# A change to a kernel

A Trainium2 kernel in raw Bass. Each change is traced through the code before it is run; then its result is given, and at the end why.

## The inputs

The reference program's inputs, by name, type and shape:

~~~text
x: float32 [3125, 64]
src: int32 [100000]
dst: int32 [100000]
edge_type_100: int32 [100000]
L0_gnn_W1: float32 [64, 64]
L0_gnn_b1: float32 [64]
L0_gnn_g1: float32 [64]
L0_gnn_be1: float32 [64]
L0_gnn_rm1: float32 [64]
L0_gnn_rv1: float32 [64]
L0_gnn_W2: float32 [64, 64]
L0_gnn_b2: float32 [64]
L0_gnn_g2: float32 [64]
L0_gnn_be2: float32 [64]
L0_gnn_rm2: float32 [64]
L0_gnn_rv2: float32 [64]
L1_gnn_W1: float32 [128, 128]
L1_gnn_b1: float32 [128]
L1_gnn_W2: float32 [128, 64]
L1_gnn_b2: float32 [64]
L2_gnn_init_rel: float32 [100, 64]
L2_gnn_c1_w_in: float32 [64, 128]
L2_gnn_c1_w_out: float32 [64, 128]
L2_gnn_c1_w_loop: float32 [64, 128]
L2_gnn_c1_w_rel: float32 [64, 128]
L2_gnn_c1_loop_rel: float32 [1, 64]
L2_gnn_c1_bias: float32 [128]
L2_gnn_c1_gamma: float32 [128]
L2_gnn_c1_beta: float32 [128]
L2_gnn_c2_w_in: float32 [128, 64]
L2_gnn_c2_w_out: float32 [128, 64]
L2_gnn_c2_w_loop: float32 [128, 64]
L2_gnn_c2_w_rel: float32 [128, 64]
L2_gnn_c2_loop_rel: float32 [1, 128]
L2_gnn_c2_bias: float32 [64]
L2_gnn_c2_gamma: float32 [64]
L2_gnn_c2_beta: float32 [64]
L3_gnn_W: float32 [64, 64]
L3_gnn_b: float32 [64]
L3_gnn_gamma: float32 [64]
L3_gnn_beta: float32 [64]
~~~

## The kernel

This version passes the check below. Parts that the changes do not touch are left out, as marked.

~~~python
from contextlib import ExitStack
import numpy as np
import concourse.bass as bass
from concourse import mybir
F32 = mybir.dt.float32
BF16 = mybir.dt.bfloat16
I32 = mybir.dt.int32
I16 = mybir.dt.int16
U16 = mybir.dt.uint16
ALU = mybir.AluOpType
ACT = mybir.ActivationFunctionType
AX = mybir.AxisListType
# ... lines 13 to 19 left out
HC = 392
COLS = 2 * HC
# ... lines 22 to 101 left out
        self.sem = ctx.enter_context(nc.semaphore(name))
# ... lines 103 to 115 left out
def gnn_stack(nc, a, out):
    ctx = ExitStack()
    with ctx:
        used = {}
        def sb(name, shape, dt, c=ctx):
            used[name] = used.get(name, 0) + 1
            if used[name] > 1:
                name = f"{name}_{used[name]}"
            return c.enter_context(nc.sbuf_tensor(name, shape, dt))
        def signal(name):
            return Signal(ctx, nc, name)
        psum = ctx.enter_context(nc.psum_tensor("psum", [P, 8 * BANK], F32))
        load = signal("load")
        store = signal("store")
        vec = signal("vec")
        act_step = signal("act_step")
        pe_step = signal("pe_step")
        pool_step = signal("pool_step")
        passed = signal("passed")
        joined = signal("joined")
        whole = ExitStack()
        running = []
        joins = [0]
        away = []
        class Stage:
            def __init__(self, block):
                self.vector, self.scalar, self.tensor, self.sync = block.vector, block.scalar, block.tensor, block.sync
                self.block = block
            def gpsimd(self, part):
                ended = joins[0]
                def begin(pool):
                    if ended:
                        pool.wait_ge(joined.sem, ended)
                    part(pool)
                self.block.gpsimd(begin)
            def __enter__(self):
                return self
            def __exit__(self, *_):
                here = [on for name, on in (("vector", self.vector), ("scalar", self.scalar), ("tensor", self.tensor),
                                            ("sync", self.sync)) if name not in away]
                joins[0] += len(here)
                def join(eng):
                    eng.drain()
                    eng.sem_inc(joined.sem, 1)
                    eng.wait_ge(joined.sem, joins[0])
                for on in here:
                    on(join)
                return False
        def leave():
            away.append("sync")
        def come_back():
            away.remove("sync")
            running[0].sync(lambda sp: sp.wait_ge(joined.sem, joins[0]))
        def together():
            return Stage(running[0]) if running else nc.Block()
        rec_d = [nc.dram_tensor(f"sorted_edges{h}", [SLOTS + 2 * UNUSED, 4], I16, kind="Internal").ap() for h in range(2)]
        typ_d = nc.dram_tensor("sorted_types", [TILES + 2 * GROUP, P], BF16, kind="Internal").ap()
        adj_d = nc.dram_tensor("adj_saved", [LO, BLOCKS * NODES], BF16, kind="Internal").ap()
        left_d = nc.dram_tensor("adj_left", [LO, BLOCKS * PITCH], BF16, kind="Internal").ap()
        table_d = {d: nc.dram_tensor(f"gather_table{d}", [2 * NODES, d], F32, kind="Internal").ap()
                   for d in (64, 128)}
        cst = sb("cst", [P, 3 * P + 8 + BLOCKS + NQ + 2], F32)
        ident, before = cst[:, 0:P], cst[:, P:2 * P]
        kept_slots = cst[:, P:P + 2 * (BLOCKS + 1)].rearrange("p (h b) -> p h b", h=2)
        iota = cst[:, 2 * P:3 * P]
        part = cst[:, 3 * P + 2:3 * P + 3]
        kvals = cst[:, 3 * P + 8:3 * P + 8 + BLOCKS]
        quad_end = cst[:, 3 * P + 8 + BLOCKS:3 * P + 8 + BLOCKS + NQ]
        first_node = cst[:, 3 * P + 8 + BLOCKS + NQ:]
        deg_half = sb("deg_half", [LO, BUCKETS], F32)
        deg_in = sb("deg_in", [LO, BLOCKS], F32)
        ones_f = sb("ones_f", [P, P], F32)
        one_col = cst[:, 3 * P + 3:3 * P + 4]
        extra_i = sb("extra_i", [1, 1], I32)
        x_room = sb("x", [P, BLOCKS * D], F32)
        nat_lo, nat_key = x_room[:, 0:QUAD * NQ], x_room[:, QUAD * NQ:2 * QUAD * NQ]
        x = x_room[0:LO, 0:BLOCKS * D].rearrange("p (s d) -> p s d", s=BLOCKS)
        dinv = sb("dinv", [LO, BLOCKS], F32)
        dinv_half = sb("dinv_half", [LO, BLOCKS, 2], F32)
        fwd1 = sb("fwd1", [D, D], F32)
# ... lines 196 to 202 stand in the diff
        ranked = signal("ranked")
        def send_records(first, past):
            @running[0].gpsimd
            def _(pool):
                for c in range(first, past):
# ... lines 208 to 216 stand in the diff
            dst_i = sb("dst_i", [P, COLS], I32, sort)
            typ_i = sb("typ_i", [P, COLS], I32, sort)
            src_f = sb("src_f", [P, COLS], F32, sort)
            key = sb("key", [P, COLS], F32, sort)
            tmp = sb("tmp", [P, COLS], F32, sort)
            run = sb("run", [P, COLS], F32, sort)
            runs = sb("runs", [P, RUNS, HC], F32, sort)
            picked = sb("picked", [P, 2, BLOCKS, HC], F32, sort)
            sq_key = sb("sq_key", [P, RUNS, HC], F32, sort)
            rank = sb("rank", [P, COLS], F32, sort)
            mask = sb("mask", [P, COLS], F32, sort)
            cnt = sb("cnt", [P, 2, BLOCKS], F32, sort)
            base = sb("base", [P, 2, BLOCKS], F32, sort)
            empty = sb("empty", [P, HT, 4], I16, sort)
            slot_of = sb("slot_of", [P, 2, BLOCKS + 1], F32, sort)
            nat_src_i = sb("nat_src_i", [QUADS, 2, QE], I32, sort)
            nat_dst_i = sb("nat_dst_i", [QUADS, 2, QE], I32, sort)
            n_src, n_dst, n_row, n_rem, n_neg, n_lo, n_key = (
                sb(n, [QUADS, 2, QE], F32, sort) for n in ("n_src", "n_dst", "n_row", "n_rem", "n_neg", "n_lo", "n_key"))
            n_row_i = sb("n_row_i", [QUADS, 2, QE], I32, sort)
            n_blk = sb("n_blk", [QUADS, 2, QE], F32, sort)
            past_it = sb("past_it", [QUADS, 2, 2], F32, sort)
            too_wide = sb("too_wide", [QUADS, 1], F32, sort)
            base_diag = sb("base_diag", [QUADS, 2, QUADS, 2], F32, sort)
            nat_made, nat_turned, nat_kept = signal("nat_made"), signal("nat_turned"), signal("nat_kept")
            ends_made, ends_spread = signal("ends_made"), signal("ends_spread")
            keys_made, key_squared, ranking = signal("keys_made"), signal("key_squared"), signal("ranking")
            picked_in = [signal(f"picked{h}") for h in range(2)]
            keys_summed = [signal(f"keys_summed{h}") for h in range(2)]
            bases_made = signal("bases_made")
            with together() as block:
                @block.vector
                def _(dve):
                    link = Chain(dve, vec)
                    for t, v in ((src_i, -1), (dst_i, -1), (typ_i, 0), (nat_src_i, -1), (nat_dst_i, -1)):
                        link(nc.vector.memset(t[:], v))
                    link(nc.vector.memset(empty[:, :, 0], -1))
                    link(nc.vector.memset(empty[:, :, 1], 0))
                    link(nc.vector.memset(empty[:, :, 2], P - 1))
                    link(nc.vector.memset(empty[:, :, 3], 0))
                    link(nc.vector.memset(rank[:], 0.0))
                    link(nc.vector.memset(ones_f[:], 1.0))
                    link.close()
            with together() as block:
                @block.sync
                def _(sp):
                    sp.dma_start(cst[:], a["const_small"]).then_inc(load.sem, 16)
                    n = 1
                    for t, name in ((src_i, "src"), (dst_i, "dst"), (typ_i, "edge_type_100")):
                        for h in range(2):
                            at = a[name][h * HALF:(h + 1) * HALF]
                            full = at[0:(P - 1) * HC].rearrange("(p c) -> p c", c=HC)
                            rest = at[(P - 1) * HC:HALF].rearrange("(p c) -> p c", p=1)
                            for rows in (slice(0, EVEN), slice(EVEN, P - 1)):
                                sp.dma_start(t[rows, h * HC:(h + 1) * HC], full[rows, :]).then_inc(load.sem, 16)
                            sp.dma_start(t[P - 1:P, h * HC:h * HC + LAST], rest).then_inc(load.sem, 16)
                            n += 3
                    for t, name in ((nat_src_i, "src"), (nat_dst_i, "dst")):
                        for h in range(2):
                            at = a[name][h * HALF:(h + 1) * HALF]
                            full = at[0:(QUADS - 1) * QE].rearrange("(p c) -> p c", c=QE)
                            rest = at[(QUADS - 1) * QE:HALF].rearrange("(p c) -> p c", p=1)
                            for rows in (slice(0, QUADS - 2), slice(QUADS - 2, QUADS - 1)):
                                sp.dma_start(t[rows, h, :], full[rows, :]).then_inc(load.sem, 16)
                            sp.dma_start(t[QUADS - 1:QUADS, h, 0:QLAST], rest).then_inc(load.sem, 16)
                            n += 3
                    for h in range(2):
                        sp.dma_start(rec_d[h][0:SLOTS, :].rearrange("(p t) w -> p (t w)", p=P),
                                     empty[:].rearrange("p t w -> p (t w)")).then_inc(store.sem, 16)
                    sp.wait_ge(load.sem, load.base + 16 * n)
                    load.base += 16 * n
                    store.base += 32
            running.append(whole.enter_context(nc.Block()))
            send_records(0, FIRST_SENT)
            with together() as block:
                @block.vector
                def _(dve):
                    link = Chain(dve, vec)
                    v = nc.vector
                    def divide(n, block):
# ... lines 297 to 309 left out
                    for h in range(2):
                        at = slice(h * HC, (h + 1) * HC)
                        link(v.tensor_scalar(rec[:, at, 1], dst_i[:, at], float(h * NODES), None, ALU.add))
                        link(v.memset(rec[:, at, 3], 0))
                    link(v.tensor_copy(rec[:, :, 2], typ_i[:]))
                    link(v.tensor_copy(rec[:, :, 0], src_i[:]))
# ... lines 316 to 409 left out
                def _(act):
                    act.wait_ge(keys_made.sem, 1)
                    for k in range(BLOCKS + 1):
                        if k < BLOCKS:
                            if k >= RUNS:
                                act.wait_ge(picked_in[1].sem, k - RUNS + 1)
                            nc.scalar.activation(sq_key[:, k % RUNS, :], key[:, HC:COLS], ACT.Square, bias=kvals[:, k:k + 1],
# ... lines 417 to 447 left out
        send_records(FIRST_SENT, COLS)
# ... lines 449 to 1388 left out
                            if g >= BEHIND:
                                for j in spans_with(g - BEHIND):
                                    if j % MANY == 0:
                                        buckets = load_buckets(j * GROUP)
                                    add_group(j, buckets)
                        link.close()
                    @block.tensor
                    def _(pe):
                        def relations(g):
                            pe.wait_ge(oh_t_made.sem, g + 1 + oh_t_made.base)
                            if g >= RELS_KEPT:
                                pe.wait_ge(mult_done.sem, g - RELS_KEPT + 1 + mult_done.base)
                            for k in range(GROUP):
                                for s in range(3):
                                    mm = nc.tensor.matmul(ps_rel[g % RELS_KEPT][:, k * RS:k * RS + W],
                                                          oh_t[g % (AHEAD + 1)][:, k * P:(k + 1) * P],
                                                          rel_parts[:, s, :], start=(s == 0), stop=(s == 2))
                            return mm
                        for g in range(early):
                            mm = relations(g)
                        mm.then_inc(rel_done.sem, 1)
                        regs = [[pe.alloc_register(f"tile{d}_{u}_{k}") for k in range(MANY * GROUP)] for u in range(2)]
                        def load_tiles(g):
                            of = regs[g // MANY % 2]
                            pe.load(of, tile_r[0:1, g * GROUP:(g + MANY) * GROUP])
                            return [pe.snap(r, min_val=0, max_val=KEPT - 1) for r in of]
                        for g in range(GROUPS):
                            if g + early < GROUPS:
                                relations(g + early)
                            pe.wait_ge(prod_done.sem, g + 1 + prod_done.base)
                            for j in spans_with(g):
                                if j % MANY == 0:
                                    tiles = load_tiles(j)
                                pe.wait_ge(oh_s_made.sem, j + 1 + oh_s_made.base)
                                if j > BEHIND:
                                    pe.wait_ge(sums_added.sem, j - BEHIND + sums_added.base)
                                for k in range(GROUP):
                                    mm = nc.tensor.matmul(ps_out[j % (BEHIND + 1)][:, k * d:(k + 1) * d], oh_s[j % OH_S][:, k, :],
                                                          prod[:, bass.ds(tiles[j % MANY * GROUP + k] * d, d)], start=True, stop=True)
                                mm.then_inc(group_done.sem, 1)
            for s in (mult_done, oh_t_made, prod_done):
                s.base += GROUPS
            for s in (oh_s_made, squared, group_done, sums_added):
                s.base += SPAN_GROUPS
            rel_done.base += 1
            for u in range(DEEP):
                gathered[u].base += 16 * GROUP * len(range(u, GROUPS, DEEP))
            for u in range(RING):
                typed[u].base += 16 * len(range(u, GROUPS, RING))
        def small_products(jobs):
            with together() as block:
                @block.tensor
                def _(pe):
                    for j, (to, lhs, rhs, turned_, first) in enumerate(jobs):
                        k, m = to.shape
                        where = psum[first:first + k, j * BANK:j * BANK + m]
                        mm = nc.tensor.transpose(where, lhs, rhs) if turned_ else \
                            nc.tensor.matmul(where, lhs, rhs, start=True, stop=True)
                        mm.then_inc(pe_step.sem, 1)
                @block.vector
                def _(dve):
                    link = Chain(dve, vec)
                    for j, (to, _, _, _, first) in enumerate(jobs):
                        k, m = to.shape
                        dve.wait_ge(pe_step.sem, pe_step.base + j + 1)
                        link(nc.vector.tensor_copy(to, psum[first:first + k, j * BANK:j * BANK + m]))
                    link.close()
            pe_step.base += len(jobs)
        feats_turned, feat_made, spectra_made, scaled = (
            signal(n) for n in ("feats_turned", "feat_made", "spectra_made", "scaled"))
        records_in, types_cast, typed_in, typed_out = (
            signal(n) for n in ("records_in", "types_cast", "types_in", "types_out"))
        def make_tables(n, d, feat, fwd, make_feat):
            with ExitStack() as c3:
                sc = [sb(f"scaled{n}_{hf}", [LO, BLOCKS, d], F32, c3) for hf in range(2)]
                if n == 1:
                    rec_s = sb("rec_s", [P, 2, HT, 4], I16, c3)
                    typ_f = sb("typ_f", [P, 2, HT], F32, c3)
                    typ_t = sb("typ_t", [CH, 2 * NCH, P], BF16, c3)
                with together() as block:
# ... lines 1469 to 1475 stand in the diff
                                               ).then_inc(records_in.sem, 16)
                    @block.tensor
                    def _(pe):
                        for c in range(CHUNKS + 1):
                            if n == 1 and c < CHUNKS:
                                first, w, blocks = chunk(c)
                                if c >= 2:
                                    pe.wait_ge(feat_made.sem, c - 1 + feat_made.base)
                                for j, b in enumerate(blocks):
                                    mm = nc.tensor.transpose(psum[0:d, c % 2 * BANK + j * LO:c % 2 * BANK + (j + 1) * LO],
                                                             x[:, b, :], ident[0:LO, 0:LO])
                                mm.then_inc(feats_turned.sem, 1)
                            if c >= 1:
                                k = c - 1
                                first, w, blocks = chunk(k)
                                pe.wait_ge(feat_made.sem, k + 1 + feat_made.base)
                                if k >= 4:
                                    pe.wait_ge(scaled.sem, 2 * (k - 3) + scaled.base)
                                for j, b in enumerate(blocks):
                                    mm = nc.tensor.matmul(psum[0:LO, (4 + k % 4) * BANK + j * d:(4 + k % 4) * BANK + (j + 1) * d],
                                                          feat[:, b * LO:(b + 1) * LO], fwd, start=True, stop=True)
                                mm.then_inc(spectra_made.sem, 1)
                        if n == 1:
                            pe.wait_ge(scaled.sem, 2 * CHUNKS + scaled.base)
                            pe.wait_ge(types_cast.sem, 1)
                            for at in range(2 * NCH):
                                nc.tensor.transpose(psum[0:CH, at * BANK:at * BANK + P],
                                                    typ_f[:, at // NCH, at % NCH * CH:(at % NCH + 1) * CH],
                                                    ident).then_inc(typed_in.sem, 1)
                    @block.scalar
                    def _(act):
                        for c in range(CHUNKS):
                            first, w, blocks = chunk(c)
                            if n == 1:
                                act.wait_ge(feats_turned.sem, c + 1)
                            make_feat(first, w, psum[0:d, c % 2 * BANK:c % 2 * BANK + w]).then_inc(feat_made.sem, 1)
                        if n == 1:
                            for at in range(2 * NCH):
                                act.wait_ge(typed_in.sem, at + 1)
                                nc.scalar.copy(typ_t[:, at, :], psum[0:CH, at * BANK:at * BANK + P]).then_inc(typed_out.sem, 1)
                    @block.vector
                    def _(dve):
                        v = nc.vector
                        for c in range(CHUNKS):
                            first, w, blocks = chunk(c)
                            at = slice(blocks[0], blocks[-1] + 1)
                            dve.wait_ge(spectra_made.sem, c + 1 + spectra_made.base)
                            for hf in range(2):
                                v.tensor_tensor(sc[hf][:, at, :],
                                                psum[0:LO, (4 + c % 4) * BANK:(4 + c % 4) * BANK + len(blocks) * d].rearrange("p (b f) -> p b f", f=d),
                                                over_blocks(dinv_half[:, at, hf], len(blocks), d), ALU.mult).then_inc(scaled.sem, 1)
                        if n == 1:
                            link = Chain(dve, vec)
                            dve.wait_ge(records_in.sem, 32)
                            v.tensor_copy(typ_f[:], rec_s[:, :, :, 2]).then_inc(types_cast.sem, 1)
                            link(v.tensor_copy(gidx_s[:, 0:TILES].rearrange("p (h t) -> p h t", h=2), rec_s[:, :, :, 1]))
                            link(v.tensor_copy(src_s[:].rearrange("p (h t) -> p h t", h=2), rec_s[:, :, :, 0]))
                            link.close()
                    @block.sync
                    def _(sp):
                        for c in range(CHUNKS):
                            first, w, blocks = chunk(c)
                            at = slice(blocks[0], blocks[-1] + 1)
                            for hf in range(2):
                                sp.wait_ge(scaled.sem, 2 * c + hf + 1 + scaled.base)
                                for rows in ROWS:
                                    sp.dma_start(table_d[d][hf * NODES + first:hf * NODES + first + w, :].rearrange("(b p) f -> p b f", p=LO)[rows, :, :],
                                                 sc[hf][rows, at, :]).then_inc(store.sem, 16)
                        if n == 1:
                            for half in range(2):
                                sp.wait_ge(typed_out.sem, (half + 1) * NCH)
                                sp.dma_start(typ_d[half * HT:(half + 1) * HT, :].rearrange("(c t) p -> t c p", t=CH),
                                             typ_t[:, half * NCH:(half + 1) * NCH, :]).then_inc(store.sem, 16)
                        sp.wait_ge(store.sem, store.base + 64 * CHUNKS + (32 if n == 1 else 0))
            for s in (feat_made, spectra_made):
                s.base += CHUNKS
            scaled.base += 2 * CHUNKS
            store.base += 64 * CHUNKS + (32 if n == 1 else 0)
        def make_spans(src_s, span_no, lo_s, bucket_r, tile_r):
            B1 = BLOCKS + 1
# ... lines 1556 to 1655 left out
        def comp_layer(c, n, d, m, feat, fwd, rel_in, y_t, norm, rel_next, make_feat, middle_f32, also=[], loaded=None,
                       beside=None, after=None):
# ... lines 1658 to 1979 left out
~~~

## The check

Each version is built for the chip and then run in the instruction-level simulator with its race detector on. The run must end, and the outputs must be finite and agree with the reference within bounds. A version can fail by a data race, a semaphore race, a deadlock, NaN or inf, wrong values, a read of memory that it has not written, or a refusal by the build. The simulator fills memory that was never written with NaN and refuses most reads of bytes that still belong to an earlier tile.

## Change 1, to the kernel above

~~~diff
--- before.py
+++ after.py
@@ -196,7 +196,8 @@
         records = ExitStack()
         rec = sb("rec", [P, COLS, 4], I16, records)
         row_i = sb("row_i", [P, COLS], I32, records)
-        sent = signal("sent")
+        IN_FLIGHT = 6
+        sent = [signal(f"sent{u}") for u in range(IN_FLIGHT)]
         nat_blk = sb("nat_blk", [P, QUAD * NQ], BF16, records)
         ends = sb("ends", [QUADS, 2, 2, 2], F32, records)
         pair_base = sb("pair_base", [QUADS, 2, 2], F32, records)
@@ -208,9 +209,11 @@
                     if c % HC == 0:
                         pool.wait_ge(ranked.sem, c // HC + 1)
                         pool.wait_ge(store.sem, store.base)
+                    if c >= IN_FLIGHT:
+                        pool.wait_ge(sent[c % IN_FLIGHT].sem, 16 * (c // IN_FLIGHT))
                     nc.gpsimd.indirect_dma_start(
                         rec_d[c // HC], bass.IndirectOffsetOnAxis(ap=row_i[:, c:c + 1], axis=0),
-                        rec[:, c, :], None).then_inc(sent.sem, 16)
+                        rec[:, c, :], None).then_inc(sent[c % IN_FLIGHT].sem, 16)
         sort = ExitStack()
         with sort:
             src_i = sb("src_i", [P, COLS], I32, sort)
@@ -1469,7 +1472,8 @@
                     if n == 1:
                         @block.gpsimd
                         def _(pool):
-                            pool.wait_ge(sent.sem, 16 * COLS)
+                            for u in range(IN_FLIGHT):
+                                pool.wait_ge(sent[u].sem, 16 * len(range(u, COLS, IN_FLIGHT)))
                             for half in range(2):
                                 pool.dma_start(rec_s[:, half, :, :].rearrange("p t w -> p (t w)"),
                                                rec_d[half][0:SLOTS, :].rearrange("(p t) w -> p (t w)", p=P)
~~~

### Trace

1. Hunks in order.
   - Hunk one adds `IN_FLIGHT = 6` and turns `sent` from one signal into six, `sent0` to `sent5`.
   - Hunk two adds, in `send_records`, a wait on `sent[c % IN_FLIGHT].sem` before each scatter from c = 6 on, and moves the increment to that semaphore.
   - Hunk three replaces the single wait for `16 * COLS` in `make_tables` by six waits ahead of the two loads of `rec_s`. No buffer, bank or shape changes.

2. Names. `signal(name)` returns a `Signal` whose `.sem` comes from `nc.semaphore(name)`. The list holds six of them, and every printed use is `sent[...]` followed by `.sem`. The names `sent0` to `sent5` are distinct. `IN_FLIGHT` is a local of `gnn_stack`, bound before `send_records` and `make_tables` are defined, so both closures find it. The `u` of the comprehension stays inside it, and the pool body in `make_tables` has its own `u`. Other uses of `sent` in omitted lines cannot be seen, but the diff touches none.

3. First trips. COLS = 2 * 392 = 784. Trips c = 0 to 5 issue without a slot wait and add 16 to `sent[0]` through `sent[5]`. At c = 6 the wait is `sent[0].sem >= 16 * 1`; only c = 0 has been issued on it, so the threshold is its whole sum. At c = 7 it is `sent[1] >= 16`. Is the wait perhaps one trip late or early? At c = 12 the threshold is 32 on `sent[0]`, with c = 0 and 6 issued: exact again.

4. Middle trip, c = 392, where the other half starts. `c % HC == 0` first waits `ranked.sem >= 2` and `store.sem >= store.base`, as before. Then 392 % 6 = 2 and 392 // 6 = 65. Earlier trips on `sent[2]` are 2, 8, ..., 386, which is 65 trips, 1040 in all. The threshold 16 * 65 = 1040 agrees.

5. Last trip, c = 783. 783 % 6 = 3 and 783 // 6 = 130. Earlier trips on `sent[3]` are 3, 9, ..., 777, namely 130. The wait for 2080 is reachable and needs every one of them.

6. Does the split into `send_records(0, FIRST_SENT)` and `send_records(FIRST_SENT, COLS)` upset the counts? `c` is the global column in both calls, and the second begins where the first ends. FIRST_SENT itself is in omitted lines, but any value leaves the sequence 0 to 783 intact. If the second call starts with `c >= 6`, its first wait refers to a DMA that the first call issued earlier on the same pool stream.

7. Can different increments meet one wait? The Trainium skill's DMA page warns that two DMAs in flight on one semaphore let a threshold pass on mixed engine completions, and asks for one semaphore per slot. Here the next DMA on slot u is issued only after the full count of the previous one: `pool.wait_ge(sent[c % IN_FLIGHT].sem, 16 * (c // IN_FLIGHT))` precedes it on the issuing engine. So one DMA at most is open per semaphore. Nothing printed clears these semaphores, and no base is needed, since the pattern runs once.

8. Deadlock. Each new wait depends solely on DMAs already issued by the same pool stream, whose inputs were ready at their issue through `ranked`. A finished DMA needs nothing from the blocked pool queue. The pool reaches later work later, yet the new waits depend on no other engine, so they add no cycle. `Stage.__exit__` does not include the pool in `here`.

9. Final waits in `make_tables`. For u = 0 to 3, `len(range(u, 784, 6))` is 131, giving 2096; for u = 4 and 5 it is 130, giving 2080. The sum 4 * 131 + 2 * 130 = 784 covers every scatter. All six waits stand before `pool.dma_start(rec_s...`, so the reads of `rec_d` follow every write. `n == 1` guards this once.

10. Data side. `rec[:, c, :]` and `row_i[:, c:c + 1]` are read at the same columns after the same `ranked` wait. The scatters into `rec_d` are more tightly ordered than before, and none loses a wait.

11. Resources. Five more semaphores are taken out of the 256 on the core, of which some are reserved. The total used is in omitted lines and cannot be formed; the printed signals number a few dozen plus small lists, leaving apparent room. The added pool waits have ordinary semaphore operands.

12. Weighing. No fault was followed to a failure. The riskiest access is the load of `rec_s` from `rec_d`, closed by `pool.wait_ge(sent[u].sem, 16 * len(range(u, COLS, IN_FLIGHT)))` over all six slots. The remaining doubt is the unseen semaphore total and unseen uses of `sent`. The forecast is that the version will pass.

Verdict before the run: it passes the check (chance of passing: 94 in 100).

### Result

The version passed the check. It also gave the right result on a Trainium2 chip.

## Why change 1 passed

A near version failed with a semaphore race:

~~~text
SemaphoreRace: Pool (I-160) waits for semaphore $108 sent >= 16, which can be met by Pool (I-142) (incremented it to 16) and also by Pool (I-157) (incremented it to 96): on hardware the wait may pass after either.
~~~

From that version to this one:

~~~diff
--- before.py
+++ after.py
@@ -197,10 +197,10 @@
         rec = sb("rec", [P, COLS, 4], I16, records)
         row_i = sb("row_i", [P, COLS], I32, records)
-        sent = signal("sent")
+        IN_FLIGHT = 6
+        sent = [signal(f"sent{u}") for u in range(IN_FLIGHT)]
         nat_blk = sb("nat_blk", [P, QUAD * NQ], BF16, records)
         ends = sb("ends", [QUADS, 2, 2, 2], F32, records)
         pair_base = sb("pair_base", [QUADS, 2, 2], F32, records)
         ranked = signal("ranked")
-        IN_FLIGHT = 6
         def send_records(first, past):
             @running[0].gpsimd
@@ -211,8 +211,8 @@
                         pool.wait_ge(store.sem, store.base)
                     if c >= IN_FLIGHT:
-                        pool.wait_ge(sent.sem, 16 * (c - IN_FLIGHT + 1))
+                        pool.wait_ge(sent[c % IN_FLIGHT].sem, 16 * (c // IN_FLIGHT))
                     nc.gpsimd.indirect_dma_start(
                         rec_d[c // HC], bass.IndirectOffsetOnAxis(ap=row_i[:, c:c + 1], axis=0),
-                        rec[:, c, :], None).then_inc(sent.sem, 16)
+                        rec[:, c, :], None).then_inc(sent[c % IN_FLIGHT].sem, 16)
         sort = ExitStack()
         with sort:
@@ -1473,5 +1473,6 @@
                         @block.gpsimd
                         def _(pool):
-                            pool.wait_ge(sent.sem, 16 * COLS)
+                            for u in range(IN_FLIGHT):
+                                pool.wait_ge(sent[u].sem, 16 * len(range(u, COLS, IN_FLIGHT)))
                             for half in range(2):
                                 pool.dma_start(rec_s[:, half, :, :].rearrange("p t w -> p (t w)"),
~~~

The risky place is the throttle that the change adds to the scatters. With six DMAs outstanding, a wait for "the oldest has finished" is sound only if no other open DMA raises the same semaphore by an increment that is not ordered after the ones the wait counts.

The near version broke this with one `sent` and `pool.wait_ge(sent.sem, 16 * (c - IN_FLIGHT + 1))`. At c = 6 that waits for 16 while the scatters c = 0 to 5 may all be open, worth 96 together. The message names these values: the wait for 16 can be met by the increment to 16 and also by the one to 96. I-142 and I-157 are likely c = 0 and c = 5. The Trainium skill's DMA page gives the chip's side: engines finish independently, so early increments of later DMAs can fill an earlier one's count.

Here `pool.wait_ge(sent[c % IN_FLIGHT].sem, 16 * (c // IN_FLIGHT))` demands everything issued so far on that slot, before the increment `.then_inc(sent[c % IN_FLIGHT].sem, 16)` of the next scatter. One DMA at most is open per semaphore. The six waits for `16 * len(range(u, COLS, IN_FLIGHT))` cover all 784 scatters before `rec_s` is loaded from `rec_d`.

The trace in hindsight. The forecast was right. Step 7 decided it: it named the risk of mixed completions on one semaphore and closed it with the per-slot wait. Steps 3 to 5 supply the thresholds, and a recount agrees: 16 at c = 6, 1040 at c = 392 after 65 trips, 2080 at c = 783 after 130. Step 9 also holds: 4 * 131 + 2 * 130 = 784, with final waits of 2096 and 2080. Step 11 and the remark on other uses of `sent` rested on left-out lines; the pass settles both, since the build accepted the five extra semaphores and no stale use of `sent` stopped it.

To carry over. When a change limits how many DMAs are in flight by waiting for the oldest, check that each wait's threshold equals everything issued so far on its semaphore, or that the increments left out are ordered after those counted. A partial count on a semaphore shared by several open DMAs is a race when the increments left out are not so ordered, while one semaphore per slot waited in full is not.
